# A change to a kernel

A Trainium2 kernel in raw Bass for eight cores. Each change is traced through the code before it is run; then its result is given, and at the end why.

## The inputs

The reference program's inputs, by name, type and shape, before any split over the cores:

~~~text
L0_attn_x: float32 [4, 4096, 1024]
L0_attn_A_ssm: float32 [1024, 16]
L0_attn_B_ssm: float32 [1024, 16]
L0_attn_C_ssm: float32 [1024, 16]
L0_attn_D_ssm: float32 [1024]
L0_attn_scale1: float32 [1024]
L0_attn_scale2: float32 [1024]
L0_attn_w1: float32 [1024, 4096]
L0_attn_b1: float32 [4096]
L0_attn_w2: float32 [4096, 1024]
L0_attn_b2: float32 [1024]
L0_ffn_g_shared: float32 [1024]
L0_ffn_W1_s: float32 [2, 1024, 4096]
L0_ffn_b1_s: float32 [2, 4096]
L0_ffn_W2_s: float32 [2, 4096, 1024]
L0_ffn_b2_s: float32 [2, 1024]
L0_ffn_g_routed: float32 [1024]
L0_ffn_W1_r: float32 [8, 1024, 4096]
L0_ffn_b1_r: float32 [8, 4096]
L0_ffn_W2_r: float32 [8, 4096, 1024]
L0_ffn_b2_r: float32 [8, 1024]
L0_ffn_centroids: float32 [1024, 8]
~~~

## The kernel

This version passes the check below. Parts that the changes do not touch are left out, as marked.

~~~python
import contextlib
import numpy as np
import ml_dtypes
import concourse.bass as bass
import concourse.mybir as mybir
from concourse.bass_utils import run_bass_kernel_spmd
F32 = mybir.dt.float32
BF16 = mybir.dt.bfloat16
AF = mybir.ActivationFunctionType
ALU = mybir.AluOpType
AX = mybir.AxisListType
D = 1024
G = 8
NS = 16
HID = 4096
NH = HID // 128
NER, NES = 8, 2
EPS_LN = 1e-5
EPS_RMS = 1e-6
EPS_FFN = 1.1920929e-7
TT = 512
NCORES = 8
U32 = mybir.dt.uint32
SLOTS = (4, 4, 4, 4, 4, 4, 3, 3, 2, 2, 2, 2, 1, 1, 1)
NI = len(SLOTS)
T0 = [sum(SLOTS[:i]) for i in range(NI + 1)]
NPT = T0[NI]
BT = 512
NSLOT = 8
NCH = 16
BATCH, SEQ = 4, 4096
CL = 16
CB = 64
NG4 = 32
def build_program(NT=4):
    TC = NT * TT
    NC = TC // CL
    NTG = TC // 128
    nc = bass.Bass("TRN2", target_bir_lowering=False)
    dr = {}
    def din(name, shape, dt=F32):
        dr[name] = nc.dram_tensor(name, list(shape), dt, kind="ExternalInput")
    din("x", (TC, D))
    din("xp", (TC, D))
    din("W1a", (NCH * 128, 2048))
    din("W2a", (NCH * 128, 2048))
    din("W1s", (NES * NCH * 128, 2048))
    din("W2s", (NES * NCH * 128, 2048))
    din("W1r", (NER * NCH * 128, 2048))
    din("W2r", (NER * NCH * 128, 2048))
    din("A_c", (128, 2048))
    din("B_c", (128, 2048))
    din("C_c", (128, 2048))
    din("A_t", (128, 128))
    din("B_t", (128, 128))
    din("C_t", (128, 128))
    din("s1_c", (128, 128))
    din("D_c", (128, 128))
    din("DTC", (128, 20))
    din("SHIFT", (128, CL * 128))
    din("SAMEQ", (128, 128))
    din("SAMEJ", (128, 128))
    din("SAMEJB", (128, 128), BF16)
    din("s2_r", (128, G))
    din("gs_r", (128, G))
    din("gr_r", (128, G))
    din("b1a_r", (128, NH))
    din("b1s_r", (128, NES * NH))
    din("b1r_t", (NER * 128, NH))
    din("b2r", (NER, D))
    din("b2a0", (128, D))
    din("b2s0", (128, D))
    din("b2s1", (128, D))
    din("cent_r", (128, G * NER))
    din("IDENT", (128, 128))
    din("ONESBF", (128, 128), BF16)
    din("IDENTB", (128, 128), BF16)
    din("TRI", (128, 128), BF16)
    din("IOTAS", (128, 96))
    out_h = nc.dram_tensor("out", [TC, D], F32, kind="ExternalOutput")
    z_d = nc.dram_tensor("z_d", [TC, D], F32, kind="Internal")
    xs_d = nc.dram_tensor("xs_d", [NPT * 128, D], BF16, kind="Internal")
    y_d = nc.dram_tensor("y_d", [NPT * 128, D], F32, kind="Internal")
    es = contextlib.ExitStack()
    with es:
        def sbt(name, shape, dt=F32):
            return es.enter_context(nc.sbuf_tensor(name, list(shape), dt))
        def sem(name):
            return es.enter_context(nc.semaphore(name))
        XB = sbt("XB", (128, 2 * G * TC))
        BIG = XB[:, 0:G * TC]
        XR = XB[:, G * TC:2 * G * TC]
        MXS = sbt("MXS", (128, 8192))
        SCR = sbt("SCR", (128, 9536))
        COEF = sbt("COEF", (128, 320))
        BIA = sbt("BIA", (128, (1 + NES) * NH))
        B1T = sbt("B1T", (128, 2 * NH))
        B2ROW = sbt("B2ROW", (128, D))
        CENT = sbt("CENT", (128, G * NER))
        IOT = sbt("IOT", (128, 96))
        IDE = sbt("IDE", (128, 128))
        IDB = sbt("IDB", (128, 128), BF16)
        TRI = sbt("TRIB", (128, 128), BF16)
        ONE = sbt("ONE", (128, 128), BF16)
        CONSTV = sbt("CONSTV", (128, 16))
        ps = [es.enter_context(nc.psum_tensor(f"ps{i}", [128, TT], F32))
              for i in range(8)]
        ld_ssm = sem("ld_ssm")
        ld_const = sem("ld_const")
        ld_x = [sem(f"ld_x{i}") for i in range(4)]
        st_z = [sem(f"st_z{i}") for i in range(4)]
        ld_zx = sem("ld_zx")
        ld_b2a = sem("ld_b2a")
        ld_ring = [sem(f"ld_ring{i}") for i in range(NSLOT)]
        ld_b2s = sem("ld_b2s")
        zero_xs = sem("zero_xs")
        put_xs = sem("put_xs")
        ld_xs = sem("ld_xs")
        ld_b1 = [sem("ld_b1_0"), sem("ld_b1_1")]
        ld_b2 = sem("ld_b2")
        st_y = [sem(f"st_y{i}") for i in range(4)]
        ld_y = [sem("ld_y0"), sem("ld_y1")]
        st_out = sem("st_out")
        dve_done = sem("dve_done")
        AT = {}
        act_set = sem("act_set")
        act_tc = sem("act_tc")
        act_sq = sem("act_sq")
        act_st = sem("act_st")
        act_norm = sem("act_norm")
        act_tw = sem("act_tw")
        act_z = sem("act_z")
        act_inv = sem("act_inv")
        act_mb = sem("act_mb")
        act_x = sem("act_x")
        act_st4 = sem("act_st4")
        act_acc = sem("act_acc")
        act_sig = sem("act_sig")
        act_u = sem("act_u")
        act_r = sem("act_r")
        pe_tc = sem("pe_tc")
        pe_sum = sem("pe_sum")
        pe_sq = sem("pe_sq")
        pe_v = sem("pe_v")
        pe_y = sem("pe_y")
        pe_zs = sem("pe_zs")
        pe_mt = sem("pe_mt")
        pe_xt = sem("pe_xt")
        pe_lg = sem("pe_lg")
        pe_cs = sem("pe_cs")
        pe_ut = sem("pe_ut")
        pe_rk = sem("pe_rk")
        pe_u1 = sem("pe_u1")
        pe_u2 = sem("pe_u2")
        pe_tr = sem("pe_tr")
        pe_r1 = sem("pe_r1")
        pe_r2 = sem("pe_r2")
        block = es.enter_context(nc.Block())
        CONSTS = (0.0, 1.0, -0.5, -1.0, EPS_LN, EPS_RMS, EPS_FFN)
        for i, val in enumerate(CONSTS):
            nc.const_aps.register(F32, float(val), CONSTV[:, i:i + 1])
        Vc = MXS[:, 0:2048]
        Tc = MXS[:, 2048:4096]
        Wc = MXS[:, 4096:6144]
        Ac = SCR[:, 0:2048]
        Bc = SCR[:, 2048:4096]
        Cc = SCR[:, 4096:6144]
        (S1C, DC, At, Bt, Ct, T1, T2) = [
            SCR[:, 6144 + 128 * i:6272 + 128 * i] for i in range(7)]
        SHIFT = MXS[:, 6144:8192]
        SAMEQ = SCR[:, 7288:7416]
        SAMEJ = SCR[:, 7416:7544]
        SAMEJB = SCR[:, 7544:7608].bitcast(BF16)
        DTN = SCR[:, 7608:7624]
        DTP = SCR[:, 7624:7625]
        J15 = SCR[:, 7625:7626]
        IS15 = SCR[:, 7626:7627]
        dA16 = SCR[:, 7640:7768]
        KV = SCR[:, 7768:7896]
        (MU, VAR_, VE_, RS_, QV_, NT2) = [
            SCR[:, 7896 + 256 * i:8152 + 256 * i] for i in range(6)]
        AAc = B2ROW[:, 0:256]
        ABc = B2ROW[:, 256:512]
        RR = B2ROW[:, 512:640]
        INV = B2ROW[:, 640:768]
        MS = B2ROW[:, 768:896]
        XBc = XB[:, :].rearrange("p (c g) -> p c g", g=128)
        XRc = XR.rearrange("p (c g) -> p c g", g=128)
        mbf = BIG[:, 0:8192].bitcast(BF16)
        ZER = SCR[:, 8192:9216]
        def sqx(i):
            o = 6144 + (i % 2) * 1024
            return MXS[:, o:o + 1024].bitcast(BF16).rearrange(
                "p (c g) -> p c g", g=32)
        def Te(g):
            o = (g % 16) * 128
            return SCR[:, o:o + 128]
        def We(g):
            o = 6144 + (g % 16) * 128
            return MXS[:, o:o + 128]
        def Ve(g):
            o = 4096 + (g % 8) * 128
            return SCR[:, o:o + 128]
        def Sb(g):
            o = 2048 + (g % 8) * 256
            return SCR[:, o:o + 256]
        def sqz(k):
            o = 5120 + (k % 2) * 256
            return SCR[:, o:o + 256].bitcast(BF16)
        def z4(k):
            return XRc[:, :, 4 * k:4 * k + 4]
        def chunks(h, q, c0, c1):
            o = h * G * TC + c0 * 128
            return XB[q * 16:(q + 1) * 16, o:o + (c1 - c0) * 128].rearrange(
                "p (c g) -> p c g", g=128)
        def rows(t, q, c0, c1):
            return t[c0 * CL:c1 * CL, q * 128:(q + 1) * 128].rearrange(
                "(c j) g -> j c g", j=CL)
        xn_bf = MXS[:, :].bitcast(BF16)
        xn_v = xn_bf.rearrange("p (dg t) -> p dg t", t=TC)
        def cv8(i):
            return COEF[:, 280 + i * G:280 + (i + 1) * G]
        MVB = 8192 + 1208
        R8 = [SCR[:, 8192 + 128 * i:8192 + 128 * (i + 1)] for i in range(7)]
        LG, SG, M1, M2, EX, TQ, CU = R8
        MB = SCR[:, 9088:9152].bitcast(BF16)
        MV = SCR[:, 9152:9184]
        ST6 = SCR[:, 9184:9208]
        C16 = [SCR[:, 9208 + 16 * i:9208 + 16 * (i + 1)] for i in range(16)]
        (VE, RS, NT_, QV, I4, AA, AB, S1, SB, G1, G2, DN, PF, P1F, P2F,
         SM) = C16
        P1U = P1F.bitcast(U32)
        P2U = P2F.bitcast(U32)
        CS8 = SCR[:, 9464:9472]
        NB8 = SCR[:, 9472:9480]
        CB8 = SCR[:, 9480:9488]
        BS8 = SCR[:, 9488:9496]
        EID = SCR[:, 9496:9511]
        IDX = COEF[:, 0:NI * NCH].bitcast(U32)
        BIX = COEF[:, 240:255].bitcast(U32)
        EIX = COEF[:, 255:270].bitcast(U32)
        IO8 = IOT[:, 0:8]
        CI = IOT[:, 23:39]
        SIZE = IOT[:, 40:55]
        BASE = IOT[:, 55:70]
        TIE = IOT[:, 70:78]
        K128 = IOT[:, 78:94]
        def g3(ap, e=8):
            return ap.rearrange("p (g e) -> p g e", e=e)
        def over_e(col, e=8):
            return col.unsqueeze(2).broadcast_to(
                [col.shape[0], col.shape[1], e])
        def over_g(row, g):
            return row.unsqueeze(1).broadcast_to(
                [row.shape[0], g, row.shape[1]])
        OH = XR[:, 14336:14456]
        SW = XR[:, 14456:14576]
        SC_ = XR[:, 14576:14696]
        RST = XR[:, 14696:14816]
        LO15 = XR[:, 14816:14831]
        PA = XR[:, 14848:15088]
        PB = XR[:, 15088:15328]
        PC = XR[:, 15328:15568]
        uh_all = XR[:, 0:8192].bitcast(BF16)
        uh_all = XR[:, 0:8192].bitcast(BF16)
        hR = XR[:, 0:8192].bitcast(BF16)
        hF = XR[:, 0:4096].bitcast(BF16)
        hS = XR[:, 8192:12288].bitcast(BF16)
        xs_sb = XR[:, 12288:14336].bitcast(BF16)
        B2T = XR[:, 12288:13312]
        XT = [XR[:, 8192:9216], XR[:, 9216:10240]]
        ZX = XR[:, 4096:12288]
        xgT = [XR[:, 14336:16384].bitcast(BF16),
               XR[:, 10240:12288].bitcast(BF16)]
        ygat = [[XR[:, (2 * a + b) * 1024:(2 * a + b + 1) * 1024]
                 for b in range(2)] for a in range(2)]
        MEAN = MV.rearrange("p (g c) -> p g c", c=2)[:, :, 0]
        VAR = MV.rearrange("p (g c) -> p g c", c=2)[:, :, 1]
        def uh(tg):
            return uh_all[:, tg * 1024:(tg + 1) * 1024]
        def acc(tg, dmh=None):
            if dmh is None:
                return BIG[:, tg * 1024:(tg + 1) * 1024]
            return BIG[:, tg * 1024 + dmh * 512:tg * 1024 + (dmh + 1) * 512]
        def ystage(s_):
            return XR[:, 8192 + s_ * 512:8192 + (s_ + 1) * 512]
        def ring(j):
            o = (j % NSLOT) * 1024
            return SCR[:, o:o + 1024].bitcast(BF16)
        def ps_bf(i):
            return ps[i][:, :].bitcast(BF16)
        NF = 8
        NU = NF + NES * 8
        NSSM = 13
        NCONST = 11
        DC_N = 40
        @block.vector
        def _(vector):
            n = [0]
            def done(ins, *key):
                ins.then_inc(dve_done, 1)
                n[0] += 1
                if key:
                    AT[key] = n[0]
            def own():
                vector.wait_ge(dve_done, n[0])
            def tt_(out, a, c, op, *key):
                own()
                done(vector.tensor_tensor(out, a, c, op), *key)
            def ts_(out, a, s1, s2, op0, op1, *key):
                own()
                done(vector.tensor_scalar(out, a, s1, s2, op0, op1), *key)
            def stt_(out, a, s, c, op0, op1, *key):
                own()
                done(vector.scalar_tensor_tensor(out, a, s, c, op0, op1),
                     *key)
# ... lines 317 to 347 left out
            for sb in range(4):
# ... lines 349 to 358 left out
                done(vector.reduce_sum(
                    va, ps[b0 + 1][:, :].rearrange("p (c g) -> p c g", g=8),
                    AX.X), "sums", sb)
                ts_(mu, mu, 1.0 / D, None, ALU.mult, ALU.bypass)
                tt_(nt, mu, mu, ALU.mult)
                stt_(va, va, 1.0 / D, nt, ALU.mult, ALU.subtract)
                ts_(ve, va, EPS_LN, None, ALU.add, ALU.bypass, "ve0", sb)
                own()
                done(vector.reciprocal(qv, ve))
# ... lines 368 to 384 left out
            def expand_v(k):
                if k >= 2:
                    vector.wait_ge(pe_v, k - 1)
                o = 4096 + (k % 2) * 512
                done(vector.tensor_tensor(
                    SCR[:, o:o + 512].rearrange("p (g q n) -> p g q n",
                                                q=G, n=NS),
                    gn3(Vc)[:, 4 * k:4 * k + 4, :].unsqueeze(2)
                    .broadcast_to([128, 4, G, NS]),
                    SAMEQ.rearrange("p (q n) -> p q n", n=NS).unsqueeze(1)
                    .broadcast_to([128, 4, G, NS]), ALU.mult), "ve", k)
            def add_y(k):
                vector.wait_ge(pe_y, k + 1)
                done(vector.tensor_tensor(
                    z4(k), z4(k), over_e(RR, 4), ALU.mult))
                own()
                done(vector.tensor_tensor(
                    z4(k), z4(k),
                    ps[4 + k % 3][:, :].rearrange("p (g c) -> p c g", g=4),
                    ALU.add), "z", k)
# ... lines 405 to 428 left out
            for blk in range(17):
                if blk < 16:
                    for c in range(8 * blk, 8 * blk + 2):
                        done(vector.tensor_scalar(
                            mbf[:, c * 128:(c + 1) * 128], XRc[:, c, :],
                            INV[:, c:c + 1], None, ALU.mult, ALU.bypass),
                            "mb", blk)
                if blk > 0:
# ... lines 437 to 491 left out
            done(vector.tensor_copy(CS8, ps[6][:, 0:8]), "cs")
            ts_(VE, VAR, EPS_LN, None, ALU.add, ALU.bypass, "ve")
            own()
            done(vector.reciprocal(QV, VE))
# ... lines 496 to 502 left out
            stt_(AB, MEAN, -1.0, AA, ALU.mult, ALU.mult)
            ts_(S1, RS, 1.0, None, ALU.add, ALU.bypass)
            stt_(SB, MEAN, -1.0, RS, ALU.mult, ALU.mult, "coef4")
            own()
# ... lines 507 to 539 left out
            vector.wait_ge(act_sig, 1)
            ts_(SG, SG, 1.0, None, ALU.add, ALU.bypass)
            own()
            done(vector.reciprocal(SG, SG))
# ... lines 544 to 577 left out
            for i, size in enumerate(SLOTS):
# ... lines 579 to 586 left out
                done(vector.max(TQ[:, 8:16], TQ[:, 0:8]))
                ts_(oh, TQ[:, 0:8], TQ[:, 8:9], None, ALU.is_equal,
                    ALU.bypass)
                stt_(NB8, oh, -float(size), NB8, ALU.mult, ALU.add)
# ... lines 591 to 607 left out
            done(vector.reduce_sum(EID, g3(SW), AX.X))
            stt_(IDX.rearrange("p (b c) -> p b c", c=NCH), over_e(EID, NCH),
                 float(NCH * 128), over_g(CI, NI), ALU.mult, ALU.add)
            ts_(BIX, EID, 128.0, CI[:, 0:1], ALU.mult, ALU.add)
            own()
# ... lines 613 to 637 left out
            def xg_evac(i):
                for tt in range(SLOTS[i]):
                    vector.wait_ge(pe_tr, T0[i] + tt + 1)
                    bank = (4 if i == 0 else 4 - 4 * ((i - 1) % 2)) + tt
                    done(vector.tensor_tensor(
                        xgT[i % 2].rearrange("p (dg t) -> p dg t", t=BT)
                        [:, :, tt * 128:(tt + 1) * 128],
                        ps_bf(bank).rearrange("p (dg t) -> p dg t", t=128),
                        over_e(cv8(4), 128), ALU.mult), "xg", i, tt)
# ... lines 647 to 670 left out
        def _(scalar):
# ... lines 672 to 696 left out
            for sb in range(4):
                c0 = sb * CB
                scalar.wait_ge(ld_x[sb], 128)
                for s_ in range(4):
                    i = 4 * sb + s_
# ... lines 702 to 724 left out
            def expand_tw(b):
# ... lines 726 to 732 left out
                o = (8 * b % 16) * 128
                for src, dst in ((Tc, SCR[:, o:o + 1024]),
                                 (Wc, MXS[:, 6144 + o:7168 + o])):
                    for q in range(G):
                        scalar.activation(
                            dst.rearrange(
                                "p (g q i) -> p g q i", q=G, i=CL)
                            [:, :, q, :],
                            src.rearrange("p (i g) -> p g i", g=128)
                            [:, 8 * b:8 * b + 8, :],
                            AF.Copy, scale=SAMEQ[:, q * CL:q * CL + 1]
                            ).then_inc(act_tw, 1)
            def square_z(k):
                scalar.wait_ge(dve_done, AT[("z", k)])
                if k >= 2:
                    scalar.wait_ge(pe_zs, k - 1)
                scalar.activation(
                    sqz(k).rearrange("p (c g) -> p c g", g=4), z4(k),
                    AF.Square).then_inc(act_z, 1)
# ... lines 752 to 837 left out
        def _(tensor):
# ... lines 839 to 846 left out
            for sb in range(4):
                c0 = sb * CB
                b0 = 2 * (sb % 2)
                tensor.wait_ge(ld_x[sb], 128)
                if sb >= 2:
                    tensor.wait_ge(dve_done, AT[("sums", sb - 2)])
# ... lines 853 to 867 left out
            def to_states(k):
                tensor.wait_ge(dve_done, AT[("ve", k)])
                if k >= 2:
                    tensor.wait_ge(dve_done, AT[("scan", k - 2)])
                for gi in range(4):
                    g = 4 * k + gi
                    ins = tensor.matmul(
                        ps[2 * (k % 2) + gi // 2][:, (gi % 2) * 256:
                                                  (gi % 2 + 1) * 256],
                        Ve(g), XBc[:, :, g], start=True, stop=True)
                ins.then_inc(pe_v, 1)
            def sum_squares(k):
                tensor.wait_ge(act_z, k + 1)
                tensor.matmul(ps[7][:, :], SAMEJB, sqz(k), start=(k == 0),
                              stop=(k == NG4 - 1)).then_inc(pe_zs, 1)
# ... lines 883 to 909 left out
                tensor.wait_ge(act_mb, 6 * (blk + 1))
                if blk >= 4:
                    tensor.wait_ge(dve_done, AT[("mT", blk - 4)])
                for c in range(8):
                    ins = tensor.transpose(
                        ps_bf(4 + blk % 4)[:, c * 128:(c + 1) * 128],
                        mbf[:, (8 * blk + c) * 128:(8 * blk + c + 1) * 128],
                        IDB[:, :])
                ins.then_inc(pe_mt, 1)
            def unit(u):
                hid = hF if u < NF else hS
                for kind in range(2):
                    j = u * 4 + kind
                    tensor.wait_ge(ld_ring[j % NSLOT], 16 * (j // NSLOT + 1))
                    w1c = ring(j)
                    for hs in range(2):
                        for tq in range(NT):
                            l = (kind * 2 + hs) * NT + tq
                            k = u * 16 + l
                            if k >= 4:
                                tensor.wait_ge(act_u, k - 3)
                            if kind == 0 and hs == 0 and u == 0:
                                tensor.wait_ge(dve_done,
                                               AT[("mT", tq * 4 + 3)])
                            if kind == 0 and hs == 0 and u == NF:
                                tensor.wait_ge(dve_done,
                                               AT[("xnT", tq * 4 + 3)])
                            last = None
                            for dg in range(G):
                                last = tensor.matmul(
                                    ps[l % 4][:, :],
                                    w1c[:, dg * 256 + hs * 128:
                                        dg * 256 + (hs + 1) * 128],
                                    xn_bf[:, dg * TC + tq * TT:
                                          dg * TC + (tq + 1) * TT],
                                    start=(dg == 0), stop=(dg == G - 1))
                            last.then_inc(pe_u1, 1)
                if u == NF:
                    tensor.wait_ge(dve_done, AT[("mb",)])
                    tensor.matmul(ps[4][:, 0:128], TRI[:, :], MB,
                                  start=True, stop=True)
                    tensor.matmul(ps[5][:, 0:128], ONE[:, :], MB,
                                  start=True, stop=True).then_inc(pe_rk, 1)
                    tensor.wait_ge(dve_done, AT[("rank",)])
                for dmh in range(2):
                    j = u * 4 + 2 + dmh
                    tensor.wait_ge(ld_ring[j % NSLOT], 16 * (j // NSLOT + 1))
                    w2c = ring(j)
                    for tg in range(NTG):
                        k = u * 32 + dmh * 16 + tg
                        if dmh == 0 and tg % 4 == 0:
                            tensor.wait_ge(act_u, u * 16 + 12 + tg // 4 + 1)
                        if k >= 4:
                            tensor.wait_ge(dve_done, AT[("u2", k - 4)])
                        last = None
                        for hsub in range(4):
                            last = tensor.matmul(
                                ps[4 + k % 4][:, :],
                                hid[:, hsub * TC + tg * 128:
                                    hsub * TC + (tg + 1) * 128],
                                w2c[:, hsub * 512:(hsub + 1) * 512],
                                start=(hsub == 0), stop=(hsub == 3))
                        last.then_inc(pe_u2, 1)
            for u in range(NF):
                unit(u)
            tensor.wait_ge(dve_done, AT[("ones32",)])
            tensor.wait_ge(act_u, NF * 16)
            last = None
            for dg in range(G):
                last = tensor.matmul(ps[6][:, 0:8], EX,
                                     CENT[:, dg * 8:(dg + 1) * 8],
                                     start=(dg == 0), stop=(dg == G - 1))
            last.then_inc(pe_cs, 1)
            def logits(tg):
                tensor.wait_ge(act_x, 2 * tg + 2)
                if tg >= 2:
                    tensor.wait_ge(dve_done, AT[("lgraw", tg - 2)])
                last = None
                for dg in range(G):
                    last = tensor.matmul(
                        ps[4 + tg % 2][:, 0:8],
                        XT[tg % 2][:, dg * 128:(dg + 1) * 128],
                        CENT[:, dg * 8:(dg + 1) * 8],
                        start=(dg == 0), stop=(dg == G - 1))
                last.then_inc(pe_lg, 1)
            for tg in range(NTG):
                b0 = (tg % 2) * 2
                if tg >= 2:
                    tensor.wait_ge(act_x, 2 * (tg - 1))
                for dg in range(G):
                    ins = tensor.transpose(
                        ps[b0 + dg // 4][:, (dg % 4) * 128:
                                         (dg % 4 + 1) * 128],
                        acc(tg)[:, dg * 128:(dg + 1) * 128], IDE[:, :])
                ins.then_inc(pe_xt, 1)
                if tg > 0:
                    logits(tg - 1)
            logits(NTG - 1)
            for tg in range(NTG):
                tensor.wait_ge(dve_done, AT[("uh", tg)])
                if tg >= 2:
                    tensor.wait_ge(dve_done, AT[("xnT", tg - 2)])
                else:
                    tensor.wait_ge(dve_done, AT[("cs",)])
                for dg in range(G):
                    ins = tensor.transpose(
                        ps_bf(6 + tg % 2)[:, dg * 128:(dg + 1) * 128],
                        uh(tg)[:, dg * 128:(dg + 1) * 128], IDB[:, :])
                ins.then_inc(pe_ut, 1)
            for u in range(NF, NU):
                unit(u)
            def transposes(i, bank):
                tensor.wait_ge(ld_xs, 16 * (i + 1))
                for tt in range(SLOTS[i]):
                    for dg in range(G):
                        ins = tensor.transpose(
                            ps_bf(bank + tt)[:, dg * 128:(dg + 1) * 128],
                            xs_sb[:, tt * 1024 + dg * 128:
                                  tt * 1024 + (dg + 1) * 128], IDB[:, :])
                    ins.then_inc(pe_tr, 1)
            tensor.wait_ge(dve_done, AT[("u2", NU * 32 - 1)])
            tensor.wait_ge(act_u, NU * 16)
            transposes(0, 4)
            for i in range(NI):
                base = 4 * (i % 2)
                other = 4 - base
                j0 = NU * 4 + i * 32
                tensor.wait_ge(dve_done, AT[("xg", i, SLOTS[i] - 1)])
                if i > 0:
                    tensor.wait_ge(dve_done, AT[("y", i - 1, 0)])
                for hc in range(NCH):
                    j = j0 + hc
                    tensor.wait_ge(ld_ring[j % NSLOT], 16 * (j // NSLOT + 1))
                    w1c = ring(j)
                    for hs in range(2):
                        hsub = hc * 2 + hs
                        if hsub >= 4:
                            tensor.wait_ge(act_r, i * NH + hsub - 3)
                        last = None
                        for dg in range(G):
                            last = tensor.matmul(
                                ps[base + hsub % 4][:, 0:128 * SLOTS[i]],
                                w1c[:, dg * 256 + hs * 128:
                                    dg * 256 + (hs + 1) * 128],
                                xgT[i % 2][:, dg * BT:
                                           dg * BT + 128 * SLOTS[i]],
                                start=(dg == 0), stop=(dg == G - 1))
                        last.then_inc(pe_r1, 1)
                    if hc == 11 and i + 1 < NI:
                        if i > 0:
                            tensor.wait_ge(dve_done, AT[("y", i - 1, 1)])
                        transposes(i + 1, other)
                if i + 1 < NI:
                    tensor.wait_ge(dve_done, AT[("xg", i + 1, SLOTS[i + 1] - 1)])
                elif i > 0:
                    tensor.wait_ge(dve_done, AT[("y", i - 1, 1)])
                for dmh in range(2):
                    bank = other if dmh == 0 else base
                    if dmh == 1:
                        tensor.wait_ge(act_r, (i + 1) * NH)
                    for h4 in range(8):
                        j = j0 + NCH + dmh * 8 + h4
                        tensor.wait_ge(ld_ring[j % NSLOT],
                                       16 * (j // NSLOT + 1))
                        w2c = ring(j)
                        last = None
                        for hq in range(4):
                            hsub = h4 * 4 + hq
                            if dmh == 0:
                                tensor.wait_ge(act_r, i * NH + hsub + 1)
                            for tt in range(SLOTS[i]):
                                last = tensor.matmul(
                                    ps[bank + tt][:, :],
                                    hR[:, hsub * BT + tt * 128:
                                       hsub * BT + (tt + 1) * 128],
                                    w2c[:, hq * 512:(hq + 1) * 512],
                                    start=(hsub == 0), stop=(hsub == NH - 1))
                        last.then_inc(pe_r2, 1)
        @block.gpsimd
        def _(gpsimd):
            gpsimd.wait_ge(pe_zs, NG4)
            def freed(j):
                if j < NU * 4:
                    u, kind = j // 4, j % 4
                    if kind < 2:
                        gpsimd.wait_ge(pe_u1, u * 16 + (kind + 1) * 8)
                    else:
                        gpsimd.wait_ge(pe_u2, u * 32 + (kind - 1) * 16)
                else:
                    i, kind = (j - NU * 4) // 32, (j - NU * 4) % 32
                    if kind < NCH:
                        gpsimd.wait_ge(pe_r1, i * NH + (kind + 1) * 2)
                    else:
                        gpsimd.wait_ge(pe_r2, i * 16 + kind - NCH + 1)
            def put_rows():
                gpsimd.wait_ge(dve_done, AT[("idx",)])
                gpsimd.wait_ge(zero_xs, 16 * NPT)
                for tg in range(NTG):
                    for pu in (P1U, P2U):
                        gpsimd.indirect_dma_start(
                            out=xs_d[:, :],
                            out_offset=bass.IndirectOffsetOnAxis(
                                ap=pu[:, tg:tg + 1], axis=0),
                            in_=uh(tg), in_offset=None
                            ).then_inc(put_xs, 16)
            for u in range(NU):
                e, c = u // 8, u % 8
                for kind in range(4):
                    j = u * 4 + kind
                    if j >= NSLOT:
                        freed(j - NSLOT)
                    ch = c * 2 + kind if kind < 2 else (kind - 2) * 8 + c
                    if u < NF:
                        src = dr["W1a" if kind < 2 else "W2a"]
                    else:
                        src = dr["W1s" if kind < 2 else "W2s"]
                        ch += (e - 1) * NCH
                    gpsimd.dma_start(out=ring(j),
                                     in_=src[ch * 128:(ch + 1) * 128, :]
                                     ).then_inc(ld_ring[j % NSLOT], 16)
                if u == NF + 2:
                    put_rows()
            for i in range(NI):
                j0 = NU * 4 + i * 32
                if i >= 2:
                    gpsimd.wait_ge(act_r, (i - 1) * NH)
                gpsimd.indirect_dma_start(
                    out=B1T[:, (i % 2) * NH:(i % 2 + 1) * NH],
                    out_offset=None, in_=dr["b1r_t"][:, :],
                    in_offset=bass.IndirectOffsetOnAxis(
                        ap=BIX[:, i:i + 1], axis=0)
                    ).then_inc(ld_b1[i % 2], 16)
                for hc in range(NCH):
                    j = j0 + hc
                    freed(j - NSLOT)
                    gpsimd.indirect_dma_start(
                        out=ring(j), out_offset=None, in_=dr["W1r"][:, :],
                        in_offset=bass.IndirectOffsetOnAxis(
                            ap=IDX[:, i * NCH + hc:i * NCH + hc + 1], axis=0)
                        ).then_inc(ld_ring[j % NSLOT], 16)
                if i == 0:
                    gpsimd.wait_ge(dve_done, AT[("acc0", NTG - 1)])
                else:
                    gpsimd.wait_ge(dve_done, AT[("y", i - 1, 1)])
                gpsimd.indirect_dma_start(
                    out=B2ROW[:, :], out_offset=None, in_=dr["b2r"][:, :],
                    in_offset=bass.IndirectOffsetOnAxis(
                        ap=EIX[:, i:i + 1], axis=0)
                    ).then_inc(ld_b2, 16)
                for kk in range(NCH):
                    j = j0 + NCH + kk
                    freed(j - NSLOT)
                    gpsimd.indirect_dma_start(
                        out=ring(j), out_offset=None, in_=dr["W2r"][:, :],
                        in_offset=bass.IndirectOffsetOnAxis(
                            ap=IDX[:, i * NCH + kk:i * NCH + kk + 1], axis=0)
                        ).then_inc(ld_ring[j % NSLOT], 16)
            for s_ in range(4):
                gpsimd.wait_ge(st_y[s_], 16 * ((2 * NPT + 3 - s_) // 4))
            for tg in range(NTG):
                if tg >= 2:
                    gpsimd.wait_ge(dve_done, AT[("out", tg - 2)])
                for kk, pu in enumerate((P1U, P2U)):
                    gpsimd.indirect_dma_start(
                        out=ygat[tg % 2][kk], out_offset=None,
                        in_=y_d[:, :],
                        in_offset=bass.IndirectOffsetOnAxis(
                            ap=pu[:, tg:tg + 1], axis=0)
                        ).then_inc(ld_y[tg % 2], 16)
        @block.sync
        def _(sync):
            def put_y(i):
                for dmh in range(2):
                    for tt in range(SLOTS[i]):
                        k = 2 * T0[i] + dmh * SLOTS[i] + tt
                        r0 = (T0[i] + tt) * 128
                        sync.wait_ge(dve_done, AT[("y", i, dmh)]
                                     - SLOTS[i] + 1 + tt)
                        sync.dma_start(
                            out=y_d[r0:r0 + 128, dmh * 512:(dmh + 1) * 512],
                            in_=ystage(k % 4)).then_inc(st_y[k % 4], 16)
            for dst, src in [
                    (Ac, dr["A_c"][:, :]),
                    (Bc, dr["B_c"][:, :]),
                    (Cc, dr["C_c"][:, :]),
                    (At, dr["A_t"][:, :]),
                    (Bt, dr["B_t"][:, :]),
                    (Ct, dr["C_t"][:, :]),
                    (S1C, dr["s1_c"][:, :]),
                    (DC, dr["D_c"][:, :]),
                    (SCR[:, 7608:7628], dr["DTC"][:, :]),
                    (SHIFT, dr["SHIFT"][:, :]),
                    (SAMEQ, dr["SAMEQ"][:, :]),
                    (SAMEJ, dr["SAMEJ"][:, :]),
                    (SAMEJB, dr["SAMEJB"][:, :])]:
                sync.dma_start(out=dst, in_=src).then_inc(ld_ssm, 16)
            for sb in range(4):
                src = dr["xp" if sb < 2 else "x"]
                lo = (sb % 2) * CB
                for q in range(G):
                    sync.dma_start(
                        out=chunks(sb // 2, q, lo, lo + CB),
                        in_=rows(src, q, lo, lo + CB)).then_inc(ld_x[sb], 16)
            for dst, src in [
                    (IDE[:, :], dr["IDENT"][:, :]),
                    (IDB[:, :], dr["IDENTB"][:, :]),
                    (TRI[:, :], dr["TRI"][:, :]),
                    (IOT[:, :], dr["IOTAS"][:, :]),
                    (CENT[:, :], dr["cent_r"][:, :]),
                    (ONE[:, :], dr["ONESBF"][:, :]),
                    (cv8(1), dr["s2_r"][:, :]),
                    (cv8(3), dr["gs_r"][:, :]),
                    (cv8(4), dr["gr_r"][:, :]),
                    (BIA[:, 0:NH], dr["b1a_r"][:, :]),
                    (BIA[:, NH:(1 + NES) * NH], dr["b1s_r"][:, :])]:
                sync.dma_start(out=dst, in_=src).then_inc(ld_const, 16)
            sync.wait_ge(dve_done, AT[("z", NG4 - 1)])
            for b in range(4):
                for q in range(G):
                    sync.dma_start(
                        out=rows(z_d, q, 32 * b, 32 * b + 32),
                        in_=chunks(1, q, 32 * b, 32 * b + 32)
                        ).then_inc(st_z[b], 16)
            sync.wait_ge(dve_done, AT[("mT", 15)])
            sync.dma_start(out=B2ROW[:, :], in_=dr["b2a0"][:, :]
                           ).then_inc(ld_b2a, 16)
            for b in range(4):
                sync.wait_ge(st_z[b], 128)
            for b in range(4):
                if b > 0:
                    sync.wait_ge(dve_done, AT[("zx", b + 1)])
                for t, src in ((0, z_d), (1, dr["x"])):
                    sync.dma_start(
                        out=ZX[:, t * 4096:(t + 1) * 4096].rearrange(
                            "p (t d) -> p t d", d=D),
                        in_=src[b * 512:(b + 1) * 512, :].rearrange(
                            "(t p) d -> p t d", p=128)
                        ).then_inc(ld_zx, 16)
                if b == 0:
                    sync.wait_ge(dve_done, AT[("zeros",)])
                    for i in range(NPT):
                        sync.dma_start(
                            out=xs_d[i * 128:(i + 1) * 128, :],
                            in_=ZER[:, 0:512].bitcast(BF16)
                            ).then_inc(zero_xs, 16)
            sync.wait_ge(dve_done, AT[("u2", 31)])
            sync.wait_ge(dve_done, AT[("zx", 5)])
            sync.dma_start(out=B2ROW[:, :], in_=dr["b2s0"][:, :]
                           ).then_inc(ld_b2s, 16)
            sync.dma_start(out=B2T, in_=dr["b2s1"][:, :]
                           ).then_inc(ld_b2s, 16)
            sync.wait_ge(put_xs, 2 * NTG * 16)
            for i in range(NI):
                if i > 0:
                    sync.wait_ge(pe_tr, T0[i])
                else:
                    sync.wait_ge(dve_done, AT[("b2sum",)])
                sync.dma_start(
                    out=xs_sb[:, 0:SLOTS[i] * D].rearrange(
                        "p (t d) -> p t d", d=D),
                    in_=xs_d[T0[i] * 128:T0[i + 1] * 128, :].rearrange(
                        "(t p) d -> p t d", p=128)).then_inc(ld_xs, 16)
                if i > 0:
                    put_y(i - 1)
            put_y(NI - 1)
            sync.wait_ge(st_out, 16 * NTG)
        return nc
def _prep_shared(inp):
    f32 = np.float32
    r = {}
    rs = lambda a: np.ascontiguousarray(a)
    A = np.asarray(inp["L0_attn_A_ssm"], f32)
    B = np.asarray(inp["L0_attn_B_ssm"], f32)
    C = np.asarray(inp["L0_attn_C_ssm"], f32)
    rep = lambda M: rs(np.repeat(M.reshape(G, 128 * NS), CL, axis=0))
    tra = lambda M: rs(M.reshape(G, 128, NS).transpose(0, 2, 1)
                       .reshape(128, 128))
    vecc = lambda v: rs(np.repeat(np.asarray(v, f32).reshape(G, 128), CL,
                                  axis=0))
    r["A_c"], r["B_c"], r["C_c"] = rep(A), rep(B), rep(C)
    r["A_t"], r["B_t"], r["C_t"] = tra(A), tra(B), tra(C)
    r["s1_c"] = vecc(inp["L0_attn_scale1"])
    r["D_c"] = vecc(inp["L0_attn_D_ssm"])
    vec8 = lambda v: rs(np.asarray(v, f32).reshape(G, 128).T)
    r["s2_r"] = vec8(inp["L0_attn_scale2"])
    r["gs_r"] = vec8(inp["L0_ffn_g_shared"])
    r["gr_r"] = vec8(inp["L0_ffn_g_routed"])
    r["b1a_r"] = rs(np.asarray(inp["L0_attn_b1"], f32).reshape(NH, 128).T)
    r["b1s_r"] = rs(np.asarray(inp["L0_ffn_b1_s"], f32)
                    .reshape(NES, NH, 128).transpose(2, 0, 1)
                    .reshape(128, NES * NH))
    r["b1r_t"] = rs(np.asarray(inp["L0_ffn_b1_r"], f32)
                    .reshape(NER, NH, 128).transpose(0, 2, 1)
                    .reshape(NER * 128, NH))
    r["b2r"] = np.asarray(inp["L0_ffn_b2_r"], f32)
    b2s = np.asarray(inp["L0_ffn_b2_s"], f32)
    r["b2s0"] = rs(np.broadcast_to(b2s[0:1], (128, D)))
    r["b2s1"] = rs(np.broadcast_to(b2s[1:2], (128, D)))
    r["b2a0"] = rs(np.broadcast_to(np.asarray(inp["L0_attn_b2"], f32)[None, :],
                                   (128, D)))
    r["cent_r"] = rs(np.asarray(inp["L0_ffn_centroids"], f32)
                     .reshape(G, 128, NER).transpose(1, 0, 2)
                     .reshape(128, G * NER))
    lay1 = lambda a: rs(np.asarray(a, f32).reshape(-1, G, 128, NCH, 256)
                        .transpose(0, 3, 2, 1, 4).reshape(-1, 2048))
    lay2 = lambda a: rs(np.asarray(a, f32).reshape(-1, 8, 4, 128, 2, 512)
                        .transpose(0, 4, 1, 3, 2, 5).reshape(-1, 2048))
    r["W1a"] = lay1(inp["L0_attn_w1"])
    r["W2a"] = lay2(inp["L0_attn_w2"])
    r["W1s"] = lay1(inp["L0_ffn_W1_s"])
    r["W2s"] = lay2(inp["L0_ffn_W2_s"])
    r["W1r"] = lay1(inp["L0_ffn_W1_r"])
    r["W2r"] = lay2(inp["L0_ffn_W2_r"])
    r["IDENTB"] = np.eye(128, dtype=f32).astype(ml_dtypes.bfloat16)
    r["TRI"] = np.triu(np.ones((128, 128), f32), 1).astype(ml_dtypes.bfloat16)
    io = np.zeros((128, 96), f32)
    io[:, 0:8] = np.arange(8)
    io[:, 23:39] = np.arange(16)[None, :] * 128 + np.arange(128)[:, None]
    io[:, 40:55] = 128 * np.array(SLOTS)
    io[:, 55:70] = 128 * np.array(T0[:NI])
    io[:, 70:78] = -np.arange(8) / 1024.0
    io[:, 78:94] = 128 * np.arange(16)
    r["IOTAS"] = io
    r["IDENT"] = np.eye(128, dtype=f32)
    r["ONESBF"] = np.ones((128, 128), dtype=ml_dtypes.bfloat16)
    import math as _m
    dt = np.exp(np.linspace(_m.log(0.001), _m.log(0.1), NS)).astype(f32)
    j = np.arange(128) % CL
    q = np.arange(128) // CL
    dtc = np.zeros((128, 20), f32)
    dtc[:, 0:NS] = dt
    dtc[:, 16] = dt[j]
    dtc[:, 17] = CL - 1 - j
    dtc[:, 18] = j == CL - 1
    r["DTC"] = dtc
    i = np.arange(CL)
    r["SHIFT"] = rs(((q[:, None, None] == q[None, None, :])
                     & (j[:, None, None] == j[None, None, :] + CL - 1
                        - i[None, :, None]))
                    .astype(f32).reshape(128, CL * 128))
    r["SAMEQ"] = (q[:, None] == q[None, :]).astype(f32)
    r["SAMEJ"] = (j[:, None] == j[None, :]).astype(f32)
    r["SAMEJB"] = r["SAMEJ"].astype(ml_dtypes.bfloat16)
    return r
def kernel(**inputs):
    TC = 2048
    NT = TC // TT
# ... lines 1357 to 1368 left out
    outs = [res.results[c]["out"] for c in range(NCORES)]
    return np.concatenate(outs, axis=0).reshape(BATCH, SEQ, D)
~~~

## The check

Each version is built for the chip and then run in the instruction-level simulator with its race detector on. The run must end, and the outputs must be finite and agree with the reference within bounds. A version can fail by a data race, a semaphore race, a deadlock, NaN or inf, wrong values, a read of memory that it has not written, or a refusal by the build. The simulator fills memory that was never written with NaN and refuses most reads of bytes that still belong to an earlier tile.

## Change 1, to the kernel above

~~~diff
--- before.py
+++ after.py
@@ -80,6 +80,8 @@
     out_h = nc.dram_tensor("out", [TC, D], F32, kind="ExternalOutput")
     z_d = nc.dram_tensor("z_d", [TC, D], F32, kind="Internal")
     xs_d = nc.dram_tensor("xs_d", [NPT * 128, D], BF16, kind="Internal")
+    W2b = nc.dram_tensor("W2b", [NER * NCH * 128, 2048], BF16,
+                         kind="Internal")
     y_d = nc.dram_tensor("y_d", [NPT * 128, D], F32, kind="Internal")
     es = contextlib.ExitStack()
     with es:
@@ -114,6 +116,7 @@
         ld_ring = [sem(f"ld_ring{i}") for i in range(NSLOT)]
         ld_b2s = sem("ld_b2s")
         zero_xs = sem("zero_xs")
+        copy_w = sem("copy_w")
         put_xs = sem("put_xs")
         ld_xs = sem("ld_xs")
         ld_b1 = [sem("ld_b1_0"), sem("ld_b1_1")]
@@ -1087,6 +1090,21 @@
                         last.then_inc(pe_r2, 1)
         @block.gpsimd
         def _(gpsimd):
+            ncopy = [0]
+            def copies(n):
+                for _ in range(n):
+                    k = ncopy[0]
+                    if k == 128:
+                        return
+                    if k >= 6:
+                        gpsimd.wait_ge(copy_w, 16 * (k - 5))
+                    r0, dst, src = k * 128, W2b, "W2r"
+                    gpsimd.dma_start(
+                        out=dst[r0:r0 + 128, :],
+                        in_=dr[src][r0:r0 + 128, :]).then_inc(copy_w, 16)
+                    ncopy[0] += 1
+            gpsimd.wait_ge(ld_x[3], 128)
+            copies(40)
             gpsimd.wait_ge(pe_zs, NG4)
             def freed(j):
                 if j < NU * 4:
@@ -1127,8 +1145,10 @@
                     gpsimd.dma_start(out=ring(j),
                                      in_=src[ch * 128:(ch + 1) * 128, :]
                                      ).then_inc(ld_ring[j % NSLOT], 16)
+                    copies(1)
                 if u == NF + 2:
                     put_rows()
+            gpsimd.wait_ge(copy_w, 16 * 128)
             for i in range(NI):
                 j0 = NU * 4 + i * 32
                 if i >= 2:
@@ -1160,7 +1180,7 @@
                     j = j0 + NCH + kk
                     freed(j - NSLOT)
                     gpsimd.indirect_dma_start(
-                        out=ring(j), out_offset=None, in_=dr["W2r"][:, :],
+                        out=ring(j), out_offset=None, in_=W2b[:, :],
                         in_offset=bass.IndirectOffsetOnAxis(
                             ap=IDX[:, i * NCH + kk:i * NCH + kk + 1], axis=0)
                         ).then_inc(ld_ring[j % NSLOT], 16)
~~~

### Trace

1. The diff, hunk by hunk.
 - A new Internal DRAM tensor `W2b`, shape (NER * NCH * 128, 2048) = (16384, 2048), BF16.
 - A new semaphore `copy_w`.
 - On gpsimd, a helper `copies(n)`, a wait `ld_x[3] >= 128`, then `copies(40)`, all before `wait_ge(pe_zs, NG4)`.
 - `copies(1)` after each ring load of the first loop, and `wait_ge(copy_w, 16 * 128)` before the routed loop.
 - The routed second-matrix gather reads `W2b[:, :]` in place of `dr["W2r"][:, :]`.

2. Shapes and bounds of `W2b`. NER = 8 and NCH = 16, so there are 128 blocks of 128 rows. `r0 = k * 128` runs 0, 128, ..., 127 * 128 = 16256, and the last slice ends at 16384, the tensor's last row. `W2r` is declared with the same row count and 2048 columns. The gather indexes with `IDX[:, i * NCH + kk]`, formed as EID * 2048 + chunk * 128 + partition, with a maximum of 7 * 2048 + 15 * 128 + 127 = 16383. In range for the same row numbering.

3. Is the copy legal where it is issued? Source `W2r` is F32 and destination `W2b` is BF16, so the DMA casts. The Trainium skill's page on DMA ties a cast during DMA to SWDGE, that is, to a DMA issued from GpSimd, and `gpsimd.dma_start` is that. Each destination row is 2048 * 2 = 4096 bytes, contiguous, and no element is named twice. The later gather is BF16 to BF16, since `ring(j)` is a BF16 bitcast of 1024 words: 2048 elements, matching a row. The cast has moved from the gather to the copy, and the matmul operand keeps its dtype.

4. Are all 128 blocks written? `copies(40)` issues k = 0..39. The first loop has NU = NF + NES * 8 = 24 units of four loads: 96 calls of `copies(1)`. 40 + 96 = 136, and `if k == 128: return` stops the last eight. k = 127 goes out at the 88th call, j = 87. Thus 128 DMAs add 16 each, 2048 in all, exactly the final wait's value. `ncopy` is a Python list changed during construction, so the count is static.

5. Can the gather read `W2b` before it lands? The last wait, `gpsimd.wait_ge(copy_w, 16 * 128)`, needs every increment of every copy. It stands on the queue that issues the gathers, ahead of all of them. Two DMAs on one queue are not ordered by issue, but this wait is for the full total, so no subset can meet it. The data of all 128 blocks is down before the first read, and never rewritten.

6. Deadlock. `wait_ge(ld_x[3], 128)` needs eight loads of 16, issued by sync for sb = 3 after plain loads with no wait printed in front of them. Waits on `copy_w` depend only on copies already issued by the same queue: at k = 6 the target is 16 with six copies (96) outstanding, at k = 127 it is 16 * 122 = 1952 with 127 issued (2032). Each is reachable. `freed(j - NSLOT)` waits on the tensor engine, which waits only for ring loads already issued before the copies. No cycle arises.

7. Which increments meet the waits inside `copies`? The lines are
 `if k >= 6: gpsimd.wait_ge(copy_w, 16 * (k - 5))` and `.then_inc(copy_w, 16)`.
 At k = 6, copies 0 to 5 are in flight, all on one semaphore, with nothing waited for between them. The wait wants 16, while as much as 96 may arrive. Is it copy 0 that supplies the 16? Not necessarily: the skill's DMA page says that each of up to 16 engines posts its own +1 when it finishes, that completion is not FIFO per issuing engine, and that two DMAs in flight sharing one semaphore can fill each other's count. Copy 1's engines can supply part of the 16, or copy 5's.

8. A middle trip. At k = 40, reached by the first `copies(1)`, the target is 16 * 35 = 560. Issued so far are 40 copies, 640. At the wait for k = 39 the threshold was 544, and copies 34 to 39 are not known to have finished. Any mixture of increments from the outstanding copies may reach 560. At the last trip, k = 127, the target 1952 stands against 2032 issued, five copies more than it counts. So 122 waits, k = 6 to 127, are partial waits over increments whose order nothing fixes.

9. Does that ambiguity harm data? The partial waits only limit how many copies are outstanding. No copy's destination is reused and no reader relies on a partial count, so the values are unaffected. The check, however, also lists a semaphore race on its own: a wait that different increments can meet. These waits fit that description on every schedule, whether or not bytes are harmed.

10. Does the printed kernel have comparable waits elsewhere? `zero_xs` is waited for at `16 * NPT`, its total; `put_xs` at `2 * NTG * 16`, its total; `ld_x[sb]` and `st_z[b]` at 128, the total of eight. `ld_ring` has one semaphore per slot, and a slot is reloaded only after `freed` shows its user finished, which had waited for the prior load. `st_y` likewise has four. `ld_xs` has a new load only after `pe_tr` shows the previous one consumed. Among the printed DMA streams, `copy_w` alone is waited for at a partial count while later increments are pending. Waits of `ld_b2s` and `ld_const` on other engines lie in left-out lines, and no claim about them is needed.

11. Remaining places. The first `copies(40)` delays the first ring loads but nothing ordered by time depends on that. `put_rows` keeps its own waits. SBUF and PSUM gain no allocation.

12. Weighing. Bounds, dtype, completeness, deadlock and the read of `W2b` all close, the last by the full wait of 2048. What stays open is the throttle: six copies share `copy_w` and the wait for 16 at k = 6 can be met by any of their increments. That is met early, before the first ring load. The forecast is a semaphore race at the `copy_w` throttle; the remaining chance is that the detector takes one queue's DMA increments as ordered.

Verdict before the run: it fails with a semaphore race (chance of passing: 23 in 100).

### Result

The version failed with a semaphore race.

~~~text
SemaphoreRace: Pool (I-23833) waits for semaphore $122 copy_w >= 16, which can be met by Pool (I-23827) (incremented it to 16) and also by Pool (I-23832) (incremented it to 96): on hardware the wait may pass after either.
~~~

## Trying a fix

Step 7 found this fault: the Pool wait `copy_w >= 16` at k = 6 counts copy 0, I-23827 (to 16), while I-23832, copy 5 (to 96), can also meet it. Each of the six in-flight copies needs its own semaphore; no other printed DMA wait has this slip.

~~~diff
--- before.py
+++ after.py
@@ -117,5 +117,5 @@
         ld_b2s = sem("ld_b2s")
         zero_xs = sem("zero_xs")
-        copy_w = sem("copy_w")
+        copy_w = [sem(f"copy_w{i}") for i in range(6)]
         put_xs = sem("put_xs")
         ld_xs = sem("ld_xs")
@@ -1098,9 +1098,10 @@
                         return
                     if k >= 6:
-                        gpsimd.wait_ge(copy_w, 16 * (k - 5))
+                        gpsimd.wait_ge(copy_w[k % 6], 16 * (k // 6))
                     r0, dst, src = k * 128, W2b, "W2r"
                     gpsimd.dma_start(
                         out=dst[r0:r0 + 128, :],
-                        in_=dr[src][r0:r0 + 128, :]).then_inc(copy_w, 16)
+                        in_=dr[src][r0:r0 + 128, :]
+                        ).then_inc(copy_w[k % 6], 16)
                     ncopy[0] += 1
             gpsimd.wait_ge(ld_x[3], 128)
@@ -1149,5 +1150,6 @@
                 if u == NF + 2:
                     put_rows()
-            gpsimd.wait_ge(copy_w, 16 * 128)
+            for s_ in range(6):
+                gpsimd.wait_ge(copy_w[s_], 16 * ((133 - s_) // 6))
             for i in range(NI):
                 j0 = NU * 4 + i * 32
~~~

Copy k waits for all k // 6 earlier copies on its semaphore, the last being copy k - 6, so no pending increment can substitute and six stay the limit. The final totals are 22, 22, 21, 21, 21 and 21 copies, 128 in all. Five more semaphores bring the declared ones to 73, under the 256 on the core, of which some are reserved. The left risk is a second fault that the early stop hid, in the gathers from `W2b` or a left-out line; it looks small. Chance of passing: 90 in 100.

The patched version passed the check.

The pass confirms that six semaphores clear the race and that no second fault shows in the simulator; the patched version was not run on a chip. The patch cures the fault and keeps up to six copies in flight. "Each of the six in-flight copies needs its own semaphore" is too strong: `16 * k` before copy k would also do on one semaphore, without that overlap. The hunks were tested only together.

## Why change 1 failed

The deciding rule is in the Trainium skill's page on DMA: a DMA's engines each post their own +1, so two DMAs in flight on one semaphore can fill each other's count. Before the change there was no copy stream: the routed gathers read the input `W2r` directly.

On a chip the data would not suffer: every gather from `W2b` stood behind the full `wait_ge(copy_w, 16 * 128)`, and no destination is reused. The partial waits only throttle. Whether a skewed throttle could strain descriptor space on the Pool queue is not run and not settled by the code.

The trace in hindsight. Step 7 decided it, and steps 8 and 9 hold with it.

Step 6 is false in "which waits only for ring loads already issued before the copies": in `unit`, the tensor engine also waits for `act_u`, `AT[("mT", ...)]`, `AT[("xnT", ...)]` and `AT[("u2", k - 4)]`. Its absence of a cycle was therefore argued too narrowly; the patched version, with the same placement of copies, ends in the simulator.

The pass also settles, for the simulator, the casting DRAM to DRAM copy and the read of `W2b`. Step 10 left waits in unprinted lines open; the pass reports no race at them.

To carry over. When a change throttles a stream of DMAs by a running count on one semaphore, check at each wait whether every increment that it does not count is ordered after the wait or after the increments that it does count; one ordered after neither races. A full-total wait before the reader protects the data but does not clear the partial waits.
